# A change to a kernel

A Trainium2 kernel in raw Bass. Each change is traced through the code before it is run; then its result is given, and at the end why.

## The inputs

The reference program's inputs, by name, type and shape:

~~~text
x: float32 [64, 64, 256]
ctx_512: float32 [64, 64, 64]
L0_attn_Wq: float32 [16, 256, 16]
L0_attn_bq: float32 [16, 16]
L0_attn_Wk: float32 [4, 256, 16]
L0_attn_bk: float32 [4, 16]
L0_attn_Wv: float32 [4, 256, 16]
L0_attn_bv: float32 [4, 16]
L0_xattn_Wc: float32 [256, 256]
L0_xattn_bc: float32 [256]
L0_ffn_gate_weight: float32 [64, 256]
L0_ffn_Wg: float32 [64, 176, 256]
L0_ffn_Wu: float32 [64, 176, 256]
L0_ffn_Wd: float32 [64, 256, 176]
L0_ffn_Sg: float32 [352, 256]
L0_ffn_Su: float32 [352, 256]
L0_ffn_Sd: float32 [256, 352]
~~~

## The kernel

This version passes the check below. Parts that the changes do not touch are left out, as marked.

~~~python
import concourse.bass as bass
from concourse import mybir
from contextlib import ExitStack
F32 = mybir.dt.float32
BF16 = mybir.dt.bfloat16
I32 = mybir.dt.int32
U32 = mybir.dt.uint32
ALU = mybir.AluOpType
ACT = mybir.ActivationFunctionType
AX = mybir.AxisListType
B, S, E = 64, 64, 256
H, G, D = 16, 4, 16
NT = B * S // 128
GT = 4
FIRST_ACT = 3
BY_POOL = 16 * (H // 2 - FIRST_ACT)
NG = NT // GT
GB = 2 * GT
TOK = 128 * GT
HH = H // 2
# ... lines 21 to 27 stand in the diff
MASKED = -1e30
NR = 3
NE, M = 64, 176
MH = M // 2
MS = 352
NGRP, TOPG, TOPK = 8, 3, 6
CAP = 96
MA, MB, MG = 128, M - 128, 16
EP = 8
EB = 2 * EP
OB = 8
XB = 6
NOKEY = float(2 ** 20)
BT = 4
NB = NT * 128 // BT // 2
GBL = TOK // BT
UNIT = 2 ** BT
ROUND = float(3 * 2 ** (22 + BT))
def due(value):
    return not isinstance(value, int) or value > 0
# ... lines 48 to 62 left out
class Ring:
    def __init__(self, uses):
        self.uses = uses
        self.at = {name: j for j, (name, _) in enumerate(uses)}
# ... lines 67 to 70 left out
    def saved(self, name):
        j = self.at[name]
        who = self.uses[j][1]
        return who, sum(w == who for _, w in self.uses[:j + 1])
    def emptied(self, name):
        j = self.at[name] - NR
        return self.saved(self.uses[j][0]) if j >= 0 else None
def pair_of(j):
    r, c, m = j // 4, j // 2 % 2, j % 2
    return 4 * c + 2 * r + m
def key_rows(g):
    h = (g - NG) // (NG // 2)
    return slice(NE * h, NE * (h + 1))
def weight_rows(g):
    h = 1 - (g - NG) // (NG // 2)
    return slice(NE * h, NE * (h + 1))
def half_blocks(g):
    i = (g - NG) % (NG // 2)
    return slice(GBL * i, GBL * (i + 1))
def half_cols(g):
    i = (g - NG) % (NG // 2)
    return slice(TOK * i, TOK * (i + 1))
def is_self(g):
    return 0 <= g < NG
def is_cross(g):
    return NG <= g < 2 * NG
def crossed(m):
    return NT <= m < 2 * NT
def routed(g):
# ... lines 100 to 106 stand in the diff
            uses += [(("TP0", m), "act"), (("TP1", m), "act")]
        if crossed(m - 2):
            uses.append((("WC", m - 2), "dve"))
        f = m + 1
        if f % 4 == 1:
            if is_self((f + 7) // 4):
                uses.append((("XT0", (f + 7) // 4), "act"))
            if is_self((f + 3) // 4):
                uses.append((("Q1", (f + 3) // 4), "act"))
            if is_cross((f + 3) // 4):
                uses.append((("XT1", (f + 3) // 4), "act"))
        elif f % 4 == 2:
            if is_self((f + 6) // 4):
                uses.append((("XT1", (f + 6) // 4), "act"))
            if is_self((f + 2) // 4):
                uses.append((("VT", (f + 2) // 4), "act"))
        elif f % 4 == 3:
            if 0 <= (f + 5) // 4 < 2 * NG:
                uses.append((("K", (f + 5) // 4), "act"))
        else:
            if is_self((f + 4) // 4):
                uses.append((("Q0", (f + 4) // 4), "act"))
            if is_cross((f + 4) // 4):
                uses.append((("XT0", (f + 4) // 4), "act"))
        if m % 4 == 1:
            if routed((m - 9) // 4):
                uses.append((("LT", (m - 9) // 4), "dve"))
            if routed((m - 13) // 4):
                uses.append((("WP", (m - 13) // 4), "dve"))
        elif m % 4 == 3:
            if routed((m - 7) // 4):
                uses += [(("XN0", (m - 7) // 4), "act"), (("XN1", (m - 7) // 4), "act")]
# ... lines 139 to 151 stand in the diff
    X, ident, ident_bf, mask, half_pow, zeros = (mem[k] for k in ("X", "ident", "ident_bf", "mask", "half_pow", "zeros"))
    xh, xhT, qT, kT, kbd, vT, vbd, ET, E_, mx, mv, st, rstd, nmr, rc, att, oT = (
        mem[k] for k in ("xh", "xhT", "qT", "kT", "kbd", "vT", "vbd", "ET", "E", "mx", "amv", "ast", "arstd", "nmr",
                         "rc", "att", "oT"))
    Sc, O, banks = mem["Sc"], mem["O"], mem["ring"]
    xnT, gate, desc, pack, logT, lg, m4, r4, sc, gs, gs2, g8, gm, tmp, tmp2, t8, wa, rmv, rst, rrstd, rnmr = (
        mem[k] for k in ("xnT", "gate", "desc", "pack", "logT", "lg", "m4", "r4", "sc", "gs", "gs2", "g8", "gm", "tmp",
                         "tmp2", "t8", "wa", "rmv", "rst", "rrstd", "rnmr"))
    s_in, s_x0, s_x, s_ctx, n_in, n_x = (w[k] for k in ("s_in", "s_x0", "s_x", "s_ctx", "n_in", "n_x"))
    s_st = sem("ln_stats")
    s_mv = sem("ln_meanvar")
    s_ve = sem("ln_vareps")
    s_pw = sem("ln_power")
    s_rs = sem("ln_rstd")
    s_xh = sem("ln_out")
    s_fill = sem("ring_filled")
    s_act = sem("ring_act")
    s_dve = sem("ring_dve")
    s_k = sem("keys_saved")
# ... lines 171 to 178 left out
    s_pv = sem("pv")
    s_rc = sem("recip")
# ... lines 181 to 186 left out
    s_rst = sem("route_stats")
    s_rmv = sem("route_meanvar")
# ... lines 189 to 194 left out
    s_kept = sem("kept_scores")
    s_scaled = sem("scaled_scores")
    s_m4 = sem("logit_max")
    s_ex = sem("logit_exp")
# ... lines 199 to 204 left out
    s_shu = sem("shared_up")
# ... lines 206 to 227 left out
    with nc.Block() as block:
        @block.sync
        def _(sp):
# ... lines 231 to 248 left out
            def late_inputs():
                sp.dma_start(w["wc_sb"][:], w["wc"].rearrange("(c p) n -> p c n", p=128)).then_inc(s_ctx, 16)
# ... lines 251 to 260 left out
            rows = w["rows"][0:NT * 128, :].rearrange("(g t p) e -> g p t e", p=128, t=GT)
# ... lines 262 to 270 left out
            for g in range(2 * NG):
# ... lines 272 to 280 left out
                if g == 1:
                    late_inputs()
                    sp.dma_start(w["rows"][NT * 128:, :], zeros[0:CAP, 0:E + NE]).then_inc(s_zd, 16)
# ... lines 284 to 300 left out
        def _(pe):
# ... lines 302 to 319 left out
            def keys(g):
                if is_self(g):
                    project(("K", g), lambda c: w["wkv_sb"][:, c, :], g)
                else:
                    out = empty_bank(("K", g))
                    if g == NG:
                        pe.wait_ge(s_ctx, 16 * 3)
                    pe.wait_ge(s_c2[g % 2], 48 * ((g - NG) // 2 + 1))
                    for u in range(2):
                        last = nc.tensor.transpose(out[:, 128 * u:128 * (u + 1)],
                                                   w["ctxA"][:, g % 2, 2 * u:2 * u + 2, :].rearrange("p t e -> p (t e)"),
                                                   ident[:])
                    last.then_inc(s_fill, 1)
# ... lines 333 to 373 left out
            def pv(m):
# ... lines 375 to 391 left out
            def out_t(m):
                out = empty_bank(("OT", m))
                pe.wait_ge(s_att, m + 1)
                for c in range(2):
                    last = nc.tensor.transpose(out[:, 128 * c:128 * (c + 1)],
                                               att[:, m % 2, 128 * c:128 * (c + 1)], ident[:])
                last.then_inc(s_fill, 1)
            def wc(m):
                out = empty_bank(("WC", m))
                pe.wait_ge(*saved(("OT", m)))
                for c in range(2):
                    last = nc.tensor.matmul(out[:, 0:E], oT[:, m % 2, c, :], w["wc_sb"][:, c, :],
                                            start=c == 0, stop=c == 1)
                last.then_inc(s_fill, 1)
            def xn_t(g):
                for c in range(2):
                    out = empty_bank((f"XN{c}", g))
                    for t in range(GT):
                        if c == 0:
                            pe.wait_ge(s_xn, GT * (g - NG) + t + 1)
                        last = nc.tensor.transpose(out[:, 128 * t:128 * (t + 1)],
                                                   xhT[:, g % 2, t // 2, 256 * (t % 2) + 128 * c:256 * (t % 2) + 128 * (c + 1)],
                                                   ident[:])
                    last.then_inc(s_fill, 1)
            def logits(g):
                out = empty_bank(("LP", g))
                pe.wait_ge(*saved(("XN1", g)))
                for c in range(2):
                    last = nc.tensor.matmul(out[0:NE, :], gate[:, c, :], xnT[:, c, TOK * (g - NG):TOK * (g - NG + 1)],
                                            start=c == 0, stop=c == 1)
                last.then_inc(s_fill, 1)
            def logits_t(g):
                out = empty_bank(("LT", g))
                pe.wait_ge(*saved(("LP", g)))
                for t in range(GT):
                    last = nc.tensor.transpose(out[:, NE * t:NE * (t + 1)], logT[:, 128 * t:128 * (t + 1)],
                                               ident[0:NE, 0:NE])
                last.then_inc(s_fill, 1)
            def weights_t(g):
                out = empty_bank(("WP", g))
                if g == NG:
                    pe.wait_ge(s_pk, 3 + BT)
                pe.wait_ge(s_te, 5 * (g - NG + 1))
                for t in range(GT):
                    last = nc.tensor.matmul(out[NE:128, 128 // BT * t:128 // BT * (t + 1)],
                                            wa[:, g % 2, t, key_rows(g)], pack[:], start=True, stop=True)
                last.then_inc(s_packed, 1)
                pe.wait_ge(s_wa, g - NG + 1)
                for t in range(GT):
                    last = nc.tensor.transpose(out[0:NE, 128 * t:128 * (t + 1)], wa[:, g % 2, t, weight_rows(g)], ident[:])
                last.then_inc(s_fill, 1)
            def shared_up(k):
                i, u = k // 6, k % 6
                (m0, n), half = MC[u // 2], u % 2
                if k == 0:
                    pe.wait_ge(s_shw, 48)
                    pe.wait_ge(s_sub, 2 * NT)
                if u == 0:
                    pe.wait_ge(*saved(("XN1", NG + i)))
                if k >= 4:
                    pe.wait_ge(s_shs, k - 3)
                for c in range(2):
                    at = half * MS + m0
                    last = nc.tensor.matmul(mem["banks"][(k + 2) % 4][0:n, :], mem["sgu"][:, c, at:at + n],
# ... lines 456 to 462 stand in the diff
                    scores(m + 2)
                if crossed(m - 2):
                    out_t(m - 2)
                if 0 <= m < 2 * NT:
                    probs_t(m)
                if crossed(m - 2):
                    wc(m - 2)
                f = m + 1
                if f % 4 == 1:
                    if is_self((f + 7) // 4):
                        xt((f + 7) // 4, 0)
                    if is_self((f + 3) // 4):
                        queries((f + 3) // 4, 1)
                    if is_cross((f + 3) // 4):
                        xt((f + 3) // 4, 1)
                elif f % 4 == 2:
                    if is_self((f + 6) // 4):
                        xt((f + 6) // 4, 1)
                    if is_self((f + 2) // 4):
                        values_t((f + 2) // 4)
                elif f % 4 == 3:
                    if 0 <= (f + 5) // 4 < 2 * NG:
                        keys((f + 5) // 4)
                else:
                    if is_self((f + 4) // 4):
                        queries((f + 4) // 4, 0)
                    if is_cross((f + 4) // 4):
                        xt((f + 4) // 4, 0)
                if m % 4 == 1:
                    if routed((m - 9) // 4):
                        logits_t((m - 9) // 4)
                    if routed((m - 13) // 4):
                        weights_t((m - 13) // 4)
                elif m % 4 == 3:
                    if routed((m - 7) // 4):
                        xn_t((m - 7) // 4)
# ... lines 499 to 506 stand in the diff
                act.wait_ge(s_rs, g + 1)
                if g >= 1:
                    act.wait_ge(s_fill, ring.filled((f"XT{t // 2}", g - 1)))
                nc.scalar.activation(xh[:, t, :], X[:, GT * (g % NG) + t, :], ACT.Identity,
                                     bias=nmr[:, g % 2, t:t + 1], scale=rstd[:, g % 2, t:t + 1]).then_inc(s_xh, 1)
            def xt(g, v):
                name = (f"XT{v}", g)
                act.wait_ge(s_fill, ring.filled(name))
                src = bank(name)[:].rearrange("p (t c q) -> p c t q", t=2, c=2)
                cols = slice(256 * v, 256 * (v + 1))
                if is_cross(g):
                    if v == 0:
                        act.wait_ge(s_sc, 4 * (g - 1))
                    nc.scalar.activation(qT[:, g % 2, :, cols].rearrange("p c (t q) -> p c t q", t=2), src,
                                         ACT.Identity, scale=SCALE).then_inc(s_act, 1)
                else:
                    nc.scalar.copy(xhT[:, g % 2, :, cols].rearrange("p c (t q) -> p c t q", t=2), src).then_inc(s_act, 1)
            def keys(g):
                name = ("K", g)
# ... lines 526 to 565 left out
            def out_t(m):
                name = ("OT", m)
                act.wait_ge(s_fill, ring.filled(name))
                nc.scalar.copy(oT[:, m % 2].rearrange("p c q -> p (c q)"), bank(name)[:, 0:E]).then_inc(s_act, 1)
# ... lines 570 to 577 left out
            def route_norm(g):
                act.wait_ge(s_rrs, g - NG + 1)
                if g >= NG + 2:
                    act.wait_ge(s_row[g % 2], 16 * ((g - NG) // 2))
                    act.wait_ge(s_fill, ring.filled(("XN1", g - 2)))
                else:
                    act.wait_ge(s_fill, ring.filled(("Q1", g - 2 if g - 2 < NG else NG - 1)))
                for t in range(GT):
                    nc.scalar.activation(xhT[:, g % 2, t // 2, 256 * (t % 2):256 * (t % 2 + 1)],
                                         X[:, GT * (g - NG) + t, :], ACT.Identity,
                                         bias=rnmr[:, g % 2, t:t + 1], scale=rrstd[:, g % 2, t:t + 1]).then_inc(s_xn, 1)
            def xn_t(g):
                for c in range(2):
                    name = (f"XN{c}", g)
                    act.wait_ge(s_fill, ring.filled(name))
                    nc.scalar.copy(xnT[:, c, TOK * (g - NG):TOK * (g - NG + 1)], bank(name)[:]).then_inc(s_act, 1)
            def logits(g):
                name = ("LP", g)
                act.wait_ge(s_fill, ring.filled(name))
                if g >= NG + 1:
                    act.wait_ge(s_fill, ring.filled(("LT", g - 1)))
                nc.scalar.copy(logT[:], bank(name)[0:NE, :]).then_inc(s_act, 1)
            def logit_exp(g):
                act.wait_ge(*saved(("LT", g)))
                nc.scalar.activation(lg[:], lg[:], ACT.Exp).then_inc(s_ex, 1)
            def weights_t(g):
                name = ("WP", g)
                act.wait_ge(s_fill, ring.filled(name))
                nc.scalar.copy(mem["wt"][weight_rows(g), half_cols(g)], bank(name)[0:NE, :]).then_inc(s_wk, 1)
            def exp(m):
                act.wait_ge(s_sub, m + 1)
                nc.scalar.activation(E_[:, m % 3, :], E_[:, m % 3, :], ACT.Exp).then_inc(s_exp, 1)
            def shared_save(k):
                n, half = MC[k // 2][1], k % 2
                act.wait_ge(s_shu, k + 1)
                nc.scalar.copy(mem["su" if half else "sg"][0:n, k // 2, :], mem["banks"][(k + 2) % 4][0:n, :]).then_inc(s_shs, 1)
# ... lines 614 to 620 stand in the diff
                    probs(m)
                if m % 4 == 2 and routed((m - 10) // 4):
                    logit_exp((m - 10) // 4)
                if m % 4 == 2 and routed((m - 6) // 4):
                    route_norm((m - 6) // 4)
                f = m + 1
                if f % 4 == 0 and is_self((f + 8) // 4):
                    normalize((f + 8) // 4, 0)
                    normalize((f + 8) // 4, 1)
                if f % 4 == 1 and is_self((f + 7) // 4):
                    normalize((f + 7) // 4, 2)
                    normalize((f + 7) // 4, 3)
                if f % 4 == 3 and is_cross((f + 5) // 4):
                    normalize((f + 5) // 4, 0)
                    normalize((f + 5) // 4, 1)
                if f % 4 == 0 and is_cross((f + 4) // 4):
                    normalize((f + 4) // 4, 2)
                    normalize((f + 4) // 4, 3)
                if f % 4 == 1:
                    if is_self((f + 7) // 4):
# ... lines 641 to 644 left out
                elif f % 4 == 3:
                    if 0 <= (f + 5) // 4 < 2 * NG:
                        keys((f + 5) // 4)
                if 0 <= m + 2 < 2 * NT:
                    exp(m + 2)
                if f % 4 == 1:
                    if is_self((f + 3) // 4):
                        queries((f + 3) // 4, 1)
                    if is_cross((f + 3) // 4):
                        xt((f + 3) // 4, 1)
                elif f % 4 == 2:
                    if is_self((f + 2) // 4):
                        values((f + 2) // 4)
                elif f % 4 == 0:
                    if is_self((f + 4) // 4):
                        queries((f + 4) // 4, 0)
                    if is_cross((f + 4) // 4):
                        xt((f + 4) // 4, 0)
                if m % 4 == 1:
                    if routed((m - 13) // 4):
                        weights_t((m - 13) // 4)
                elif m % 4 == 3:
                    if routed((m - 7) // 4):
                        xn_t((m - 7) // 4)
# ... lines 669 to 677 stand in the diff
                if g == 0 and t == 0:
                    dve.wait_ge(s_x0, 16)
                if g == 1 and t == 0:
                    dve.wait_ge(s_x, n_x)
                if is_cross(g) and t == 0:
                    dve.wait_ge(s_res, 4 * (g - NG) + 4)
                nc.vector.bn_stats(st[:, t, :], X[:, GT * (g % NG) + t, :]).then_inc(s_st, 1)
            def meanvar(g, t):
                if t == 0 and g >= 2:
                    dve.wait_ge(s_rs, g - 1)
                dve.wait_ge(s_st, 4 * g + t + 1)
                nc.vector.bn_aggr(mv[:, g % 2, t, :], st[:, t, :]).then_inc(s_mv, 1)
            def shift(m):
                dve.wait_ge(s_sc, m + 1)
                sc = Sc[m % 2][:].rearrange("p r (h k) -> p (r h) k", k=S)
                nc.vector.reduce_max(mx[:, m % 2, :], sc, AX.X).then_inc(s_mx, 1)
                if m >= 3:
                    dve.wait_ge(s_fill, ring.filled(("TP1", m - 3)))
                dve.wait_ge(s_mx, m + 1)
# ... lines 697 to 699 left out
            def recip(m):
                dve.wait_ge(s_pv, m + 1)
                o = O[:, 0:H * VW].rearrange("p (h v) -> p h v", v=VW)
                nc.vector.reciprocal(rc[:, m % 2, :], o[:, :, D]).then_inc(s_rc, 1)
            def output(m):
                o = O[:, 0:H * VW].rearrange("p (h v) -> p h v", v=VW)
                if crossed(m - 2):
                    dve.wait_ge(s_fill, ring.filled(("OT", m - 2)))
                elif m >= 2:
                    dve.wait_ge(s_res, m - 1)
                dve.wait_ge(s_rc, m + 1)
                nc.vector.tensor_tensor(att[:, m % 2, :].rearrange("p (h d) -> p h d", d=D), o[:, :, 0:D],
                                        rc[:, m % 2, :].unsqueeze(2).to_broadcast([128, H, D]),
                                        ALU.mult).then_inc(s_att, 1)
            def wc(m):
                name = ("WC", m)
                dve.wait_ge(s_fill, ring.filled(name))
                if m % GT == 0:
                    dve.wait_ge(s_b, m // GT - NG + 1)
                nc.vector.tensor_tensor(X[:, m - NT, :], bank(name)[:, 0:E], X[:, m - NT, :], ALU.add).then_inc(s_dve, 1)
            def route_stats(m):
                n = m - NT
                dve.wait_ge(s_dve, ring.saved(("WC", m))[1])
                nc.vector.bn_stats(rst[:, n % GT, :], X[:, n, :]).then_inc(s_rst, 1)
            def route_meanvar(m):
                n = m - NT
                if n % GT == 0 and n >= 2 * GT:
                    dve.wait_ge(s_rrs, n // GT - 1)
                dve.wait_ge(s_rst, n + 1)
                nc.vector.bn_aggr(rmv[:, n // GT % 2, n % GT, :], rst[:, n % GT, :]).then_inc(s_rmv, 1)
# ... lines 730 to 735 stand in the diff
                nc.vector.tensor_tensor(lg[:], lt, m4[:].unsqueeze(2).to_broadcast([128, GT, NE]),
                                        ALU.subtract).then_inc(s_dve, 1)
            def groups(g):
                i = g - NG
                dve.wait_ge(s_ex, i + 1)
                if i >= 1:
                    dve.wait_ge(s_scaled, i)
                nc.vector.reduce_sum(r4[:], lg[:], AX.X).then_inc(s_sm, 1)
                nc.vector.reduce_max(gs[:], lg[:].rearrange("p t (g e) -> p (t g) e", e=NE // NGRP),
                                     AX.X).then_inc(s_sm, 1)
                dve.wait_ge(s_sm, 3 * i + 1)
                nc.vector.reciprocal(r4[:], r4[:]).then_inc(s_sm, 1)
                dve.wait_ge(s_sm, 3 * i + 3)
                for t in range(GT):
                    nc.vector.max(g8[:, t, :], gs[:, NGRP * t:NGRP * (t + 1)]).then_inc(s_g8, 1)
            def groups_kept(g):
                i = g - NG
                dve.wait_ge(s_g8, 5 * i + 4)
                nc.vector.memset(g8[:, :, TOPG:8], -1.0).then_inc(s_g8, 1)
                dve.wait_ge(s_g8, 5 * i + 5)
                for t in range(GT):
                    nc.vector.match_replace(gs2[:, NGRP * t:NGRP * (t + 1)], g8[:, t, :],
                                            gs[:, NGRP * t:NGRP * (t + 1)], -1.0).then_inc(s_gm, 1)
                dve.wait_ge(s_gm, 5 * i + 4)
                nc.vector.tensor_scalar(gm[:], gs2[:], 0.0, None, ALU.is_lt).then_inc(s_gm, 1)
            def experts(g):
                i = g - NG
                dve.wait_ge(s_kept, i + 1)
                for t in range(GT):
                    nc.vector.max(t8[:, t, :], tmp[:, t, :]).then_inc(s_t8, 1)
                dve.wait_ge(s_t8, 5 * i + 4)
                nc.vector.memset(t8[:, :, TOPK:8], -1.0).then_inc(s_t8, 1)
                dve.wait_ge(s_t8, 5 * i + 5)
                for t in range(GT):
                    nc.vector.match_replace(tmp2[:, t, :], t8[:, t, :], tmp[:, t, :], -1.0).then_inc(s_te, 1)
                dve.wait_ge(s_te, 5 * i + 4)
                if i >= 2:
                    dve.wait_ge(s_fill, ring.filled(("WP", g - 2)))
                    dve.wait_ge(s_wst[g % 2], 16 * (i // 2))
                nc.vector.tensor_scalar(wa[:, g % 2, :, key_rows(g)], tmp2[:], 0.0, None, ALU.is_lt).then_inc(s_te, 1)
            def keys(g):
                i, packed = g - NG, bank(("WP", g))[NE:128, 0:GBL]
                blk = mem["keys"][key_rows(g), half_blocks(g)]
                dve.wait_ge(s_packed, i + 1)
                nc.vector.scalar_tensor_tensor(out=blk, in0=packed, scalar=0.0, in1=desc[key_rows(g), half_blocks(g)],
                                               op0=ALU.is_gt, op1=ALU.mult).then_inc(s_blk, 1)
                dve.wait_ge(s_blk, i + 1)
# ... lines 783 to 789 stand in the diff
                if 0 <= m + 2 < 2 * NT:
                    shift(m + 2)
                f = m + 1
                gp, gx, t = (f + 12) // 4, (f + 9) // 4, f % 4
                if is_self(gp):
                    stats(gp, t)
                if is_cross(gx):
                    stats(gx, (f + 1) % 4)
                if crossed(m - 2):
                    wc(m - 2)
                if is_self(gp):
                    meanvar(gp, t)
                if is_cross(gx):
                    meanvar(gx, (f + 1) % 4)
                if crossed(m - 2):
                    route_stats(m - 2)
                if m % 4 == 1 and routed((m - 9) // 4):
                    logits((m - 9) // 4)
                if m % 4 == 1 and routed((m - 13) // 4):
                    keys((m - 13) // 4)
                if crossed(m - 2):
                    route_meanvar(m - 2)
                if m % 4 == 2 and routed((m - 10) // 4):
                    groups((m - 10) // 4)
                if m % 4 == 3 and routed((m - 11) // 4):
# ... lines 815 to 820 stand in the diff
                pool.wait_ge(s_mv, 4 * (g + 1))
                if g >= 2:
                    pool.wait_ge(s_xh, 4 * (g - 1))
                nc.gpsimd.tensor_scalar(rstd[:, g % 2, :], mv[:, g % 2, :, 1], EPS, None, ALU.add).then_inc(s_ve, 1)
                pool.wait_ge(s_ve, g + 1)
                nc.gpsimd.tensor_tensor(rstd[:, g % 2, :], rstd[:, g % 2, :], half_pow[:, 0:GT],
                                        ALU.pow).then_inc(s_pw, 1)
                pool.wait_ge(s_pw, 2 * g + 1)
                nc.gpsimd.tensor_tensor(nmr[:, g % 2, :], mv[:, g % 2, :, 0], rstd[:, g % 2, :],
                                        ALU.mult).then_inc(s_pw, 1)
                pool.wait_ge(s_pw, 2 * g + 2)
                nc.gpsimd.tensor_scalar(nmr[:, g % 2, :], nmr[:, g % 2, :], -1.0, None, ALU.mult).then_inc(s_rs, 1)
            def route_deviation(g):
                i, k = g - NG, g % 2
                pool.wait_ge(s_rmv, 4 * (i + 1))
                if i >= 2:
                    pool.wait_ge(s_xn, 4 * (i - 1))
                nc.gpsimd.tensor_scalar(rrstd[:, k, :], rmv[:, k, :, 1], EPS, None, ALU.add).then_inc(s_rve, 1)
                pool.wait_ge(s_rve, i + 1)
                nc.gpsimd.tensor_tensor(rrstd[:, k, :], rrstd[:, k, :], half_pow[:, 0:GT], ALU.pow).then_inc(s_rpw, 1)
                pool.wait_ge(s_rpw, 2 * i + 1)
                nc.gpsimd.tensor_tensor(rnmr[:, k, :], rmv[:, k, :, 0], rrstd[:, k, :], ALU.mult).then_inc(s_rpw, 1)
                pool.wait_ge(s_rpw, 2 * i + 2)
                nc.gpsimd.tensor_scalar(rnmr[:, k, :], rnmr[:, k, :], -1.0, None, ALU.mult).then_inc(s_rrs, 1)
            def keep(g):
                i = g - NG
                pool.wait_ge(s_gm, 5 * (i + 1))
                nc.gpsimd.tensor_tensor(tmp[:].rearrange("p t (g e) -> p (t g) e", e=NE // NGRP),
                                        lg[:].rearrange("p t (g e) -> p (t g) e", e=NE // NGRP),
                                        gm[:].unsqueeze(2).to_broadcast([128, GT * NGRP, NE // NGRP]),
                                        ALU.mult).then_inc(s_kept, 1)
                pool.wait_ge(s_kept, i + 1)
                nc.gpsimd.tensor_tensor(sc[:], tmp[:], r4[:].unsqueeze(2).to_broadcast([128, GT, NE]),
                                        ALU.mult).then_inc(s_scaled, 1)
            def weigh(g):
                i = g - NG
                pool.wait_ge(s_scaled, i + 1)
                pool.wait_ge(s_te, 5 * (i + 1))
                if i >= 2:
                    pool.wait_ge(s_wst[g % 2], 16 * (i // 2))
                nc.gpsimd.tensor_tensor(wa[:, g % 2, :, weight_rows(g)], sc[:], wa[:, g % 2, :, key_rows(g)],
                                        ALU.mult).then_inc(s_wa, 1)
# ... lines 863 to 886 left out
                nc.gpsimd.tensor_scalar(vbd[:, :, :, :, h, D], vbd[:, :, :, :, h, D], mem["halfmask"][:, h:h + 1], None,
                                        ALU.add).then_inc(s_clr, 1)
            deviation(1)
            pool.wait_ge(s_k, 1)
            first_keys(nc.gpsimd, FIRST_ACT, HH, s_kbf)
            nc.gpsimd.memset(kbd[1][:], 0.0).then_inc(s_clr, 1)
            def pack_matrix():
                for h in range(2):
                    if h == 0:
                        pool.wait_ge(s_res, 7)
                    else:
                        pool.wait_ge(s_pk, 1)
                    nc.gpsimd.iota(desc[NE * h:NE * (h + 1), :], pattern=[[-BT * UNIT, NB]],
                                   base=(NT * 128 - BT * NB * h) * UNIT, channel_multiplier=0,
                                   allow_small_or_imprecise_dtypes=True).then_inc(s_pk, 1)
                pool.wait_ge(s_pk, 2)
                nc.gpsimd.memset(pack[:], 0.0).then_inc(s_pk, 1)
                for i in range(BT):
                    pool.wait_ge(s_pk, i + 3)
# ... lines 906 to 912 stand in the diff
                if f % 4 == 3 and 2 <= (f + 9) // 4 < NG:
                    deviation((f + 9) // 4)
                if f % 4 == 2 and is_cross((f + 6) // 4):
                    deviation((f + 6) // 4)
                if f % 4 == 1 and is_cross((f + 3) // 4):
                    bias((f + 3) // 4)
                if m % 4 == 1 and routed((m - 5) // 4):
                    route_deviation((m - 5) // 4)
                if f % 4 == 2 and is_cross((f + 2) // 4):
                    values((f + 2) // 4)
                if m % 4 == 3 and routed((m - 11) // 4):
                    keep((m - 11) // 4)
                if m % 4 == 0 and routed((m - 12) // 4):
# ... lines 926 to 931 stand in the diff
        out += [("U", g, u) for u in range(6)] + [("D", g, t) for t in range(GT)]
    return out
def moe_phase(nc, ctx, mem, w):
    def sem(name):
        return ctx.enter_context(nc.semaphore(f"m_{name}"))
    X, ident, xnT, key, wt, kw, nz, outs, top1, low, left, cand, off, bits, top2, both, thr, top, tokf, slot, mark, lastk, sg, su, hT, sh, tokens, targets = (
        mem[k] for k in ("X", "ident", "xnT", "keys", "wt", "kw", "nz", "outs", "top1", "low", "left", "cand", "off", "bits", "top2", "both", "thr", "top", "tokf", "slot",
                         "mark", "lastk", "sg", "su", "hT", "sh", "tokens", "targets"))
    xg, xT, sil, hid, wcol, own, lastone, lastrow = (
        mem[k] for k in ("xg", "xT", "sil", "hid", "wcol", "own", "lastone", "lastrow"))
    lastsb = mem["lastsb"]
    P = mem["banks"]
    sgu, sd, wgu, wda, wdb = mem["sgu"], mem["sd"], w["wgu_sb"], w["wda_sb"], w["wdb_sb"]
    hidb, every = mem["hidb"], mem["every"]
    s_w, s_wd = w["s_w"], w["s_wd"]
    y0 = xnT[:].rearrange("p c n -> p (c n)").rearrange("p (g t e) -> p g t e", t=GT, e=E)
    wgu_words = wgu[:].rearrange("p j n -> p (j n)")
    free = [wgu_words[:, GT * E * g:GT * E * (g + 1)].rearrange("p (t e) -> p t e", e=E) for g in range(NG + 4)]
    y1 = free[0:NG]
    y0 = [y0[:, 0], y0[:, 1], free[NG], free[NG + 1], y0[:, 4], y0[:, 5], free[NG + 2], free[NG + 3]]
    hT3 = xnT[:, 0, 0:3 * TOK].rearrange("p (c n) -> p c n", n=TOK)
    tk = xnT[:, 1, 0:NT * 64]
    wgu_cols = [wgu[:, j, :].rearrange("p (c n) -> p c n", c=2) for j in range(EB)]
    sums = [y[0:NT * 128, :].rearrange("(g t p) e -> g p t e", p=128, t=GT) for y in w["sums"]]
# ... lines 956 to 964 left out
    def at_slot(e):
        return SLOTS.get(e)
    def ups(g, u):
        return 6 * g + u + 1 - SOON
# ... lines 969 to 1024 left out
    with nc.Block() as block:
# ... lines 1026 to 1258 left out
        def _(pool):
# ... lines 1260 to 1318 left out
            for m, fill in ((own, 0.0), (lastone, 1.0), (lastrow, float(NT * 128 + CAP - 1))):
# ... lines 1320 to 1333 left out
            nc.gpsimd.iota(tk, pattern=[[-UNIT, NT * 64]], base=NT * 128 * UNIT, channel_multiplier=0,
# ... lines 1335 to 1350 left out
        def _(dve):
# ... lines 1352 to 1379 left out
            def weigh(e):
                j = e % OB
                dve.wait_ge(s_d, e // 2 + 1)
                dve.wait_ge(s_wc, e + 1)
                if e >= OB:
                    dve.wait_ge(s_s[e % 2], 16 * ((e - OB) // 2 + 1))
                    dve.wait_ge(s_l[j], 16 * (e // OB))
                nc.vector.tensor_scalar(outs[:, j, :], DP[e % 2][0:CAP, 0:E], wcol[:, j:j + 1], None,
                                        ALU.mult).then_inc(s_o, 1)
# ... lines 1389 to 1440 left out
            nc.vector.tensor_scalar(thr[0:NE, :], top[NE:128, CAP - 2:CAP - 1], float(UNIT * NT * 64), None,
# ... lines 1442 to 1446 left out
            nc.vector.tensor_scalar(lastk[NE:128, 5:6], lastk[NE:128, 2:3], float(-UNIT * NT * 128),
# ... lines 1448 to 1458 left out
            nc.vector.tensor_scalar(tokf[NE:128, 0:CAP - 1], mark[NE:128, 0:CAP - 1], 1.0 / UNIT, float(NT * 128),
                                    ALU.mult, ALU.add)
            nc.vector.tensor_scalar(tokf[NE:128, CAP - 1:CAP], lastk[NE:128, 2:3], 1.0 / UNIT, float(NT * 128),
# ... lines 1462 to 1476 left out
            for e in range(NE + 2):
# ... lines 1478 to 1481 left out
                if e >= 3 and e % 2 == 1:
                    weigh(e - 3)
                    weigh(e - 2)
# ... lines 1485 to 1523 left out
def decoder_layer(nc, x, ctx_rows, wq, bq, wk, bk, wv, bv, wc, bc, gate, sgu, sd, wgu, wd, out):
    ctx = ExitStack()
    with ctx:
# ... lines 1527 to 1531 left out
        rows_d = nc.dram_tensor("rows_d", (NT * 128 + CAP, E + NE), F32, kind="Internal").ap()
        sums_d = [nc.dram_tensor(f"sum{k}_d", (NT * 128 + CAP, E), F32, kind="Internal").ap() for k in range(2)]
        lasts_d = nc.dram_tensor("lasts_d", (NE, E), F32, kind="Internal").ap()
        mem = {}
        mem["X"] = sb("X", [128, NT, E])
# ... lines 1537 to 1541 left out
        w = dict(gate=gate, x=x, ctx=ctx_rows, wq=wq, bq=bq, wk=wk, bk=bk, wv=wv, bv=bv, wc=wc, bc=bc, rows=rows_d,
                 sums=sums_d, lasts=lasts_d, wgu=wgu, wd=wd, sgu=sgu, sd=sd, out=out)
        mem["keys"] = sb("keys", [128, NB])
        mem["wt"] = sb("wt", [128, NT * 64])
        early = ExitStack()
        stack.append(early)
        mem["xnT"] = sb("xnT", [128, 2, NT * 128])
# ... lines 1549 to 1668 left out
def kernel(**inputs):
# ... lines 1670 to 1676 left out
    arrays = {
# ... lines 1678 to 1685 left out
        "wc": a["xattn_Wc"].T,
# ... lines 1687 to 1702 left out
~~~

## The check

Each version is built for the chip and then run in the instruction-level simulator with its race detector on. The run must end, and the outputs must be finite and agree with the reference within bounds. A version can fail by a data race, a semaphore race, a deadlock, NaN or inf, wrong values, a read of memory that it has not written, or a refusal by the build. The simulator fills memory that was never written with NaN and refuses most reads of bytes that still belong to an earlier tile. The race detector takes semaphore waits and drains, with what follows from them, as order. Queue order serves between TensorE's matmuls and transposes, except in the row-tile case below; on another engine it does not order a compute instruction's write after an earlier compute instruction's read, whatever the distance. It also counts as data races, when nothing orders them, two engines on one PSUM bank and 32-partition quadrant, reads included; two matmuls from different row tiles of one tiling mode into one bank and quadrant; and two Pool instructions in which different Q7 cores both read or both write the same 16 partitions, the cores being counted from each operand's start partition. A wait on an engine's compute instruction covers its earlier compute instructions. Most reads of SBUF or PSUM bytes last written under another tensor's name are refused, padding included.

## Change 1, to the kernel above

~~~diff
--- before.py
+++ after.py
@@ -21,7 +21,7 @@
 HQ = H // 4
 ZROW = (B * S + 96) * E // (128 * NG)
 NZ = 262
-FIRST, LAST = -13, 2 * NT + 10
+FIRST, END = -13, 2 * NT
 VW = D + 1
 SCALE = 0.25
 EPS = 1e-5
@@ -100,7 +100,7 @@
     return NG <= g < 2 * NG
 def ring_uses():
     uses = []
-    for m in range(FIRST, LAST):
+    for m in range(FIRST, END):
         if crossed(m - 2):
             uses.append((("OT", m - 2), "act"))
         if 0 <= m < 2 * NT:
@@ -139,13 +139,16 @@
         elif m % 4 == 0:
             if routed((m - 8) // 4):
                 uses.append((("LP", (m - 8) // 4), "act"))
+    last, g = END - 1, 2 * NG - 1
+    uses += [(("OT", last - 1), "act"), (("WC", last - 1), "dve"), (("OT", last), "act"), (("LP", g - 1), "act"),
+             (("WC", last), "dve"), (("LT", g - 1), "dve"), (("XN0", g), "act"), (("XN1", g), "act"),
+             (("WP", g - 2), "dve"), (("LP", g), "act"), (("LT", g), "dve"), (("WP", g - 1), "dve"), (("WP", g), "dve")]
     return uses
 GE = 4
 MC = [(0, 128), (128, 128), (256, MS - 256)]
-AT = {2 * NT + k: (k,) for k in range(8)} | {2 * NT + 8: (8, 9)}
 GS = 2
 SAVED = 6
-SOON = SAVED + 4
+SOON = SAVED
 def attention_phase(nc, ctx, mem, w):
     def sem(name):
         return ctx.enter_context(nc.semaphore(f"a_{name}"))
@@ -456,7 +459,7 @@
                                             xnT[:, c, TOK * i:TOK * (i + 1)], start=c == 0, stop=c == 1)
                 last.then_inc(s_shu, 1)
             pe.wait_ge(s_in, n_in)
-            for m in range(FIRST, LAST):
+            for m in range(FIRST, END):
                 if 0 <= m - 1 < 2 * NT:
                     pv(m - 1)
                 if 0 <= m + 2 < 2 * NT:
@@ -499,8 +502,26 @@
                 elif m % 4 == 0:
                     if routed((m - 8) // 4):
                         logits((m - 8) // 4)
-                for k in AT.get(m, ()):
-                    shared_up(k)
+            last, g = END - 1, 2 * NG - 1
+            pv(last)
+            out_t(last - 1)
+            wc(last - 1)
+            out_t(last)
+            logits(g - 1)
+            wc(last)
+            logits_t(g - 1)
+            shared_up(0)
+            shared_up(1)
+            xn_t(g)
+            weights_t(g - 2)
+            logits(g)
+            logits_t(g)
+            shared_up(2)
+            weights_t(g - 1)
+            shared_up(3)
+            shared_up(4)
+            weights_t(g)
+            shared_up(5)
         @block.scalar
         def _(act):
             def normalize(g, t):
@@ -614,7 +635,7 @@
             act.wait_ge(s_in, n_in)
             nc.scalar.mul(w["bqs_sb"][:], w["bq_sb"][:], SCALE).then_inc(s_bq, 1)
             act.wait_ge(s_bq, 1)
-            for m in range(FIRST, LAST):
+            for m in range(FIRST, END):
                 if crossed(m - 2):
                     out_t(m - 2)
                 if 0 <= m < 2 * NT:
@@ -669,9 +690,24 @@
                 elif m % 4 == 0:
                     if routed((m - 8) // 4):
                         logits((m - 8) // 4)
-                for k in AT.get(m - 1, ()):
-                    if k < SAVED:
-                        shared_save(k)
+            last, g = END - 1, 2 * NG - 1
+            out_t(last - 1)
+            out_t(last)
+            logits(g - 1)
+            logit_exp(g - 1)
+            route_norm(g)
+            xn_t(g)
+            weights_t(g - 2)
+            logits(g)
+            shared_save(0)
+            logit_exp(g)
+            shared_save(1)
+            shared_save(2)
+            weights_t(g - 1)
+            shared_save(3)
+            shared_save(4)
+            weights_t(g)
+            shared_save(5)
         @block.vector
         def _(dve):
             def stats(g, t):
@@ -730,6 +766,8 @@
             def logits(g):
                 i, name = g - NG, ("LT", g)
                 dve.wait_ge(s_fill, ring.filled(name))
+                if i >= 1:
+                    dve.wait_ge(s_kept, i)
                 lt = bank(name)[:, 0:GT * NE].rearrange("p (t e) -> p t e", e=NE)
                 nc.vector.reduce_max(m4[:], lt, AX.X).then_inc(s_m4, 1)
                 dve.wait_ge(s_m4, i + 1)
@@ -783,7 +821,7 @@
                 if i < NG - 1:
                     dve.wait_ge(s_wk, i + 1)
                 nc.vector.tensor_tensor(blk, blk, packed, ALU.add).then_inc(s_dve, 1)
-            for m in range(FIRST, LAST):
+            for m in range(FIRST, END):
                 if 0 <= m - 1 < 2 * NT:
                     recip(m - 1)
                     output(m - 1)
@@ -815,6 +853,25 @@
                     groups_kept((m - 11) // 4)
                 if m % 4 == 0 and routed((m - 12) // 4):
                     experts((m - 12) // 4)
+            last, g = END - 1, 2 * NG - 1
+            recip(last)
+            output(last)
+            for m in (last - 1, last):
+                wc(m)
+                route_stats(m)
+                route_meanvar(m)
+            logits(g - 1)
+            experts(g - 2)
+            groups(g - 1)
+            groups_kept(g - 1)
+            experts(g - 1)
+            keys(g - 2)
+            logits(g)
+            groups(g)
+            groups_kept(g)
+            keys(g - 1)
+            experts(g)
+            keys(g)
         @block.gpsimd
         def _(pool):
             def deviation(g):
@@ -906,7 +963,7 @@
                     nc.gpsimd.affine_select(out=pack[:], in_=pack[:], compare_op=ALU.not_equal,
                                             fill=float(2 ** (BT - 1 - i)), base=-i, pattern=[[-BT, 128 // BT]],
                                             channel_multiplier=1).then_inc(s_pk, 1)
-            for m in range(FIRST, LAST):
+            for m in range(FIRST, END):
                 if m == 8:
                     pack_matrix()
                 f = m + 1
@@ -926,6 +983,13 @@
                     weigh((m - 12) // 4)
                 if 0 <= m - 1 < NT:
                     residual(m - 1)
+            g = 2 * NG - 1
+            route_deviation(g)
+            weigh(g - 2)
+            keep(g - 1)
+            weigh(g - 1)
+            keep(g)
+            weigh(g)
 def late_pieces():
     out = []
     for g in range(GE, NG):
~~~

### Trace

**Step 1, the diff in order.**
- `LAST` (74) becomes `END = 2 * NT` = 64. With NT=32, NG=8, groups 8 to 15 are taken as routed.
- `ring_uses`: the loop ends at 63 and 13 listed uses follow, over the NR=3 ring banks.
- `AT` is removed; `SOON` drops from 10 to 6.
- PE: the loop is cut and a written tail follows, with `shared_up(0..5)`.
- ACT: a tail with `shared_save(0..5)`.
- DVE `logits`: a new wait on `s_kept`. The loop is cut and a tail follows, with `logits(14)` before `experts(13)` and `keys(13)` and `keys(14)` later.
- Pool: a tail with `route_deviation(15)` before `weigh(13)`.

**Step 2, is any work lost or doubled?** With last=63 and g=15, the old trips 64 to 73 gave:
- PE: pv 63, OT/WC 62 and 63, LP 14 and 15, LT 14 and 15, WP 13 to 15, XN 15.
- ACT: the matching saves, `logit_exp` 14 and 15, `route_norm(15)`.
- DVE: recip/output 63, wc, route_stats and route_meanvar 62 and 63, experts 13 to 15, logits, groups and groups_kept 14 and 15, keys 13 to 15.
- Pool: weigh 13 to 15, route_deviation 15, keep 14 and 15.

Each appears once in the tails. Trip 63 still holds `groups_kept(13)` and `keep(13)` ((63-11)//4=13), and `xn_t(14)`.

**Step 3, do the semaphore counts follow the list?**
- `s_fill` on PE: OT62, WC62, OT63, LP14, WC63, LT14, XN0, XN1, WP13, LP15, LT15, WP14, WP15. The list is the same.
- `s_act`: OT62, OT63, LP14, XN0, XN1, LP15, as `act` does.
- `s_dve`: WC62, WC63, LT14, WP13, LT15, WP14, WP15. DVE runs wc, wc, logits(14), keys(13), logits(15), keys(14), keys(15), so the counts agree.

**Step 4, bank reuse three uses back.** Before OT62 come WC61, XN0 14 and XN1 14. OT62 needs WC61; WC62 needs XN0 14; OT63 needs XN1 14; LP14 needs OT62; WC63 needs WC62; LT14 needs OT63; XN0 15 needs LP14; XN1 15 needs WC63; WP13 needs LT14; LP15 needs XN0; LT15 needs XN1; WP14 needs WP13; WP15 needs LP15. Each emptying instruction stands earlier on its own queue than anything that depends on the new fill. WP13 is also read by ACT, though `saved` names only DVE; `keys` has `dve.wait_ge(s_wk, i + 1)` before its last add for i=5 and 6, so DVE's increment covers ACT's copy. For i=7 no ring use follows. In a WP bank DVE reads rows 64 to 127 while PE and ACT use rows 0 to 63: different quadrants, which the Trainium skill's PSUM page says do not collide.

**Step 5, does `logits(14)` overwrite `lg` too early?** Formerly `experts(13)` came first and waited on `s_kept`. Now `logits(14)`, i=6, waits `s_kept` >= 6, the increment of `keep(13)`'s read of `lg`. For i=7 it waits 7, `keep(14)`. DVE's own reads of `lg` are covered by the `s_sm` wait at 3i+3. In the loop, `logits(g)` is at m=4g+9 and `keep(g-1)` at 4g+7, so no cycle arises. `m4` is safe: before `logits(15)`, `groups(14)` waits `s_ex` 7, which follows the subtraction.

**Step 6, the scratch of keep, experts and weigh.**
- `tmp`: `keep(14)` waits `s_gm` 35, raised after `experts(13)` on DVE, whose reads were awaited at `s_te` 29. Pool's own read of `tmp` is covered by `weigh(13)` waiting `s_scaled` 6.
- `sc`: `weigh(13)` reads it and `keep(14)` rewrites it after waiting its own `s_kept` 7, a later Pool instruction.
- `r4`: `groups(14)` waits `s_scaled` 6.
- `gm`: `groups_kept(15)` follows `logits(15)`'s `s_kept` 7.
- `t8`, `tmp2`, `g8`, `gs`, `gs2`: each rewrite follows an own-queue wait past the last read.
- Pool operands here span all partitions from 0, so each core keeps its own 16.

**Step 7, the `wa` slots.** `experts(14)` writes slot 0 after filled(WP12) and `s_wst[0]` 48. `experts(15)` writes slot 1 after filled(WP13) and `s_wst[1]` 48. With `experts(14)` now ahead of `keys(13)`, PE's `weights_t(13)` may still read slot 1, which `experts(14)` does not touch.

**Step 8, could the new order stop?**
- PE reaches wc(63) needing only ACT out_t(63); DVE then raises `s_rmv` 32, Pool does `route_deviation(15)`, and ACT `route_norm(15)` feeds `xn_t(15)`.
- ACT holds `logit_exp(14)` before `route_norm`: it needs LT14, whose DVE save needs PE `logits_t(14)`, placed before `xn_t(15)`.
- `weights_t(13)` needs experts(13) and weigh(13), both without need of it.
- `experts(14)` needs keep(14), after weigh(13) and groups_kept(14).
- `keys(13)` needs `s_wk` 6, ACT before `logits(15)`.
- `logit_exp(15)` sits after `shared_save(0)`, whose `shared_up(0)` is earlier on PE.
- `weights_t(14)` needs weigh(14) and keys(13).
- `experts(15)` sits after `keys(14)`, which needs ACT `weights_t(14)`, itself after `shared_save(2)`; `shared_up(2)` precedes PE `weights_t(14)`.
- `shared_up(4)` needs `s_shs` 1 and `shared_up(5)` needs 2, both already issued by ACT. Progress reaches the end.

The SP queue's store order is left out; `route_norm(15)` needs only row 13, and `experts(15)` only the weight store of 13.

**Step 9, the remaining buffers.** `oT` slot 0 for m=62 follows filled(OT62), after wc(60) on PE. `att` slot 1 waits filled(OT61). `xhT` slot 1 waits `s_row[1]` 48 and filled(XN1 13). `logT` for 15 waits filled(LT14). `route_stats` waits on `s_dve`, covering earlier readers of `rst`. `shared_up(0)` still waits `s_sub` 64, and it comes later than before.

**Step 10, does `SOON = 6` break the expert phase?** Pieces 6 to 9 now belong to that phase. `ups(g, u)` gives 6+0+1-6 = 1 for the first. Piece 6 takes bank 0 under the same rotation, last used by piece 2 and saved here by `shared_save(2)`. The uses of `ups` are left out; nothing printed contradicts them. Other uses of `LAST` or `AT` are not visible either.

**Step 11, weighing.** No printed line yields a race, a cycle or a miscount. The riskiest new access is the subtraction in `logits(14)` writing `lg` ahead of `experts(13)`, closed by `dve.wait_ge(s_kept, i)`. What remains is the hidden handling of `SOON`. The forecast is that it passes.

Verdict before the run: it passes the check (chance of passing: 82 in 100).

### Result

The version passed the check. It also gave the right result on a Trainium2 chip.

## Why change 1 passed

A near version failed with a data race:

~~~text
RaceCondition: Single-core race (core 0)
WRITE(lg) without proper synchronization with prior op READ(lg) which is Pool instruction #193, but this WRITE is only synchronized with Pool instructions through #192.
Prior Instruction I-7072 :  PL TensorTensor wait:S[a_group_step]>=30 out=[dt.float32@tmp_set:[[256, 128], [1, 256]]] in=[dt.float32@lg_set:[[256, 128], [1, 256]], dt.float32@gm_set:[[32, 128], [1, 32], [0, 8]]] op=AluOpType.mult  update:S[a_kept_scores]++1
[cut]
~~~

From that version to this one:

~~~diff
--- before.py
+++ after.py
@@ -698,8 +698,8 @@
             route_norm(g)
             xn_t(g)
+            weights_t(g - 2)
             logits(g)
             shared_save(0)
             logit_exp(g)
-            weights_t(g - 2)
             shared_save(1)
             shared_save(2)
@@ -767,4 +767,6 @@
                 i, name = g - NG, ("LT", g)
                 dve.wait_ge(s_fill, ring.filled(name))
+                if i >= 1:
+                    dve.wait_ge(s_kept, i)
                 lt = bank(name)[:, 0:GT * NE].rearrange("p (t e) -> p t e", e=NE)
                 nc.vector.reduce_max(m4[:], lt, AX.X).then_inc(s_m4, 1)
@@ -864,6 +866,6 @@
             groups_kept(g - 1)
             experts(g - 1)
+            keys(g - 2)
             logits(g)
-            keys(g - 2)
             groups(g)
             groups_kept(g)
~~~

The weakest place is DVE `logits(14)` in the new tail. It now stands before `experts(13)`, whose `dve.wait_ge(s_kept, i + 1)` had protected `lg` in the original kernel: there `experts(g-1)` runs at m=4g+8 and `logits(g)` at m=4g+9. Pool's `keep(13)` reads `lg` in its first multiply. In the tail only the added `if i >= 1: dve.wait_ge(s_kept, i)` orders that read before the subtraction that writes `lg`. With i=6 it waits for 6, exactly the increment of `keep(13)`.

The near version lacks those two lines. Its message names the earlier read: a Pool multiply of `lg_set` and `gm_set` into `tmp_set`, with a wait of 30. `pool.wait_ge(s_gm, 5 * (i + 1))` gives 30 at i=5, so this is `keep(13)`. The write is not identified by an instruction id; it is likely the subtraction in `logits(14)`.

The rule comes from the check, and the message shows it: a write needs a wait that covers the earlier read on another engine. The Trainium skill's architecture page likewise says engines run in parallel and synchronize only through semaphores. For i=7 `experts(14)` already supplies a wait for 7, so the new line decides only `logits(14)`.

The trace in hindsight. The forecast was right. Step 5 decided it, and step 11 named the same access and line. One clause of step 8 is too narrow: PE's `wc(63)` needs not only ACT `out_t(63)` but also DVE's `output(63)` and, by step 4, DVE's `wc(62)`; both stand earlier on DVE, so the step's conclusion holds. Recounted: `s_kept` 6 and 7 for i=6 and 7, `s_gm` 35 for `keep(14)`, `s_te` 29, `s_wst` 48, the thirteen listed uses, and the bank pairs of step 4 all agree with the code. Step 8 set aside the left-out SP store order. Step 10 assumed the bank rotation of piece 6 and the uses of `ups`, which are left out. The pass settles both for the check, and the chip run gave the right result.

To carry over. When a tail is reordered so that a buffer's next writer moves ahead of a step, check whether that step's wait was the only one covering another engine's read of the buffer, and recount the semaphore value at the writer's new place.
